# Three graph attention layers over sorted edges, then a normalised MLP

A Trainium2 kernel in Tile, and a series of changes to it. Each change is traced through the code, then its result is given.

The kernel first finds, for each of 49 blocks of 128 destination nodes, where its edges start in the sorted edge list, and keeps that, at most `E - C`, in `starts0`. Each layer runs `node_pass`, which writes the projections `xl` and `xr` and an initial `state` to DRAM, and then `edge_pass`, which takes 4608 edges per block and round. In `edge_pass` DMAs load edge data and gather source rows, TensorE forms logits and sums over one-hot matrices into PSUM, and VectorE and ScalarE keep a running maximum and rescaled softmax sums in `st`. In the first layer the same matmuls also accumulate an edge count and 96 edge-attribute sums, which go to `esum`. A final pass normalises the last layer, divides the attribute sums by the count and applies a two-layer MLP; slots and semaphores are generated from the reads and writes of each tile.

## The inputs

The reference program's inputs, by name, type and shape:

~~~text
x: float32 [6250, 128]
src: int32 [206250]
dst: int32 [206250]
edge_attr_96: float32 [206250, 96]
L0_gnn_W1l: float32 [128, 128]
L0_gnn_b1l: float32 [128]
L0_gnn_W1r: float32 [128, 128]
L0_gnn_b1r: float32 [128]
L0_gnn_a1: float32 [4, 32]
L0_gnn_c1: float32 [128]
L0_gnn_g1: float32 [128]
L0_gnn_be1: float32 [128]
L0_gnn_W2l: float32 [128, 128]
L0_gnn_b2l: float32 [128]
L0_gnn_W2r: float32 [128, 128]
L0_gnn_b2r: float32 [128]
L0_gnn_a2: float32 [4, 32]
L0_gnn_c2: float32 [128]
L0_gnn_g2: float32 [128]
L0_gnn_be2: float32 [128]
L0_gnn_W3l: float32 [128, 128]
L0_gnn_b3l: float32 [128]
L0_gnn_W3r: float32 [128, 128]
L0_gnn_b3r: float32 [128]
L0_gnn_a3: float32 [1, 128]
L0_gnn_c3: float32 [128]
L0_gnn_g3: float32 [128]
L0_gnn_be3: float32 [128]
L1_gnn_u: float32 [64, 64]
L1_gnn_W1: float32 [288, 256]
L1_gnn_b1: float32 [256]
L1_gnn_gamma: float32 [256]
L1_gnn_beta: float32 [256]
L1_gnn_W2: float32 [256, 128]
L1_gnn_b2: float32 [128]
~~~

## The kernel

This version passes the check below.

~~~python
from contextlib import ExitStack
import concourse.bass as bass
import concourse.tile as tile
from concourse import bass_isa, mybir
from concourse.bass import ds
from concourse.masks import make_identity
from concourse._compat import with_exitstack
F32 = mybir.dt.float32
I32 = mybir.dt.int32
AF = mybir.ActivationFunctionType
ALU = mybir.AluOpType
AX = mybir.AxisListType
ET = mybir.EngineType
PSUM = bass.MemoryType.PSUM
DRAM = bass.MemoryType.DRAM
P = 128
N, E, F, FE = 6250, 206250, 128, 96
NB = (N + P - 1) // P
NPAD = NB * P
G = 36
C = G * P
QT = 4
NQ = G // QT
UB = 7
NI = NB // UB
RMAX = (E + C - 1) // C
BIG = 1.0e30
EPS = 1e-5
HEADS = (4, 4, 1)
@with_exitstack
def gnn_kernel(ctx: ExitStack, tc: tile.TileContext, t, out):
    nc = tc.nc
    const = ctx.enter_context(tc.tile_pool(name="const", bufs=1))
    dram = ctx.enter_context(tc.tile_pool(name="dram", bufs=1, space=DRAM))
    ident = const.tile([P, P], F32, name="ident")
    make_identity(nc, ident)
    ones = const.tile([1, P], F32, name="ones")
    nc.vector.memset(ones, 1.0)
    negbig = const.tile([P, 1], F32, name="negbig")
    nc.vector.memset(negbig, -BIG)
    epst = const.tile([P, 1], F32, name="epst")
    nc.vector.memset(epst, EPS)
    io_row = const.tile([P, P], F32, name="io_row")
    nc.gpsimd.iota(io_row, pattern=[[1, P]], base=0, channel_multiplier=0,
                   allow_small_or_imprecise_dtypes=True)
    io_col = const.tile([P, G], F32, name="io_col")
    nc.gpsimd.iota(io_col, pattern=[[1, G]], base=0, channel_multiplier=G,
                   allow_small_or_imprecise_dtypes=True)
    tabs = const.tile([P, 3, NB], F32, name="tabs")
    nc.gpsimd.iota(tabs[:, 1, :], pattern=[[P, NB]], base=0, channel_multiplier=0,
                   allow_small_or_imprecise_dtypes=True)
    nc.gpsimd.iota(tabs[:, 2, :], pattern=[[P, NB]], base=0, channel_multiplier=1,
                   allow_small_or_imprecise_dtypes=True)
    wcat, brow, attb, attc, attr, cbc, gbc, bebc = ([] for _ in range(8))
    for l, H in enumerate(HEADS):
        k = str(l + 1)
        w = const.tile([P, 2 * F], F32, name=f"wcat{l}")
        nc.sync.dma_start(out=w[:, :F], in_=t["W" + k + "l"])
        nc.sync.dma_start(out=w[:, F:], in_=t["W" + k + "r"])
        b = const.tile([1, 2 * F], F32, name=f"brow{l}")
        nc.scalar.dma_start(out=b[:, :F], in_=t["b" + k + "l"].unsqueeze(0))
        nc.scalar.dma_start(out=b[:, F:], in_=t["b" + k + "r"].unsqueeze(0))
        a = t["a" + k].rearrange("h c -> (h c)")
        ab = const.tile([P, F], F32, name=f"attb{l}")
        nc.sync.dma_start(out=ab, in_=a.partition_broadcast(P))
        ac = const.tile([P, H], F32, name=f"attc{l}")
        nc.vector.memset(ac, 0.0)
        W = F // H
        for h in range(H):
            nc.scalar.dma_start(out=ac[h * W:(h + 1) * W, h:h + 1],
                                in_=a[h * W:(h + 1) * W].unsqueeze(1))
        ar = const.tile([P, H, P], F32, name=f"attr{l}")
        nc.vector.tensor_copy(ar, ac.unsqueeze(2).to_broadcast([P, H, P]))
        vs = []
        for v in ("c", "g", "be"):
            vb = const.tile([P, F], F32, name=f"{v}bc{l}")
            nc.sync.dma_start(out=vb, in_=t[v + k].partition_broadcast(P))
            vs.append(vb)
        for lst, x in zip((wcat, brow, attb, attc, attr, cbc, gbc, bebc), (w, b, ab, ac, ar, *vs)):
            lst.append(x)
    starts0 = const.tile([P, NB], F32, name="starts0")
    nrounds = const.tile([P, 1], I32, name="nrounds")
    with tc.tile_pool(name="rng", bufs=1) as rp, tc.tile_pool(name="rngw", bufs=2) as rw:
        PP = 125
        W = E // PP
        d2 = rp.tile([PP, W], I32, name="d2")
        nc.sync.dma_start(out=d2, in_=t["dst"].rearrange("(p w) -> p w", p=PP))
        bi = rp.tile([PP, W], I32, name="bi")
        nc.vector.tensor_scalar(bi, d2, 7, None, op0=ALU.arith_shift_right)
        bf = rp.tile([PP, W], F32, name="bf")
        nc.vector.tensor_copy(bf, bi)
        up = rp.tile([PP, W], F32, name="up")
        nc.gpsimd.iota(up, pattern=[[1, W]], base=1, channel_multiplier=W,
                       allow_small_or_imprecise_dtypes=True)
        dn = rp.tile([PP, W], F32, name="dn")
        nc.vector.tensor_scalar(dn, up, -1.0, float(E + 1), op0=ALU.mult, op1=ALU.add)
        mx = rp.tile([P, 2, NB], F32, name="mx")
        nc.vector.memset(mx, 0.0)
        for b in range(NB):
            eq = rw.tile([PP, W], F32, name="eq")
            nc.vector.tensor_scalar(eq, bf, float(b), None, op0=ALU.is_equal)
            junk = rw.tile([PP, W], F32, name="junk")
            for s, ids in ((0, up), (1, dn)):
                nc.vector.tensor_tensor_reduce(
                    out=junk, in0=eq, in1=ids, scale=1.0, scalar=0.0, op0=ALU.mult, op1=ALU.max,
                    accum_out=mx[:PP, s, b:b + 1])
        ends = rp.tile([P, 2, NB], F32, name="ends")
        nc.gpsimd.partition_all_reduce(ends.rearrange("p s b -> p (s b)"),
                                       mx.rearrange("p s b -> p (s b)"), P, bass_isa.ReduceOp.max)
        nc.vector.tensor_scalar(starts0, ends[:, 1, :], -1.0, float(E), op0=ALU.mult, op1=ALU.add)
        nc.vector.tensor_scalar(starts0, starts0, float(E - C), None, op0=ALU.min)
        ln = rp.tile([P, NB], F32, name="ln")
        nc.vector.tensor_sub(ln, ends[:, 0, :], starts0)
        lm = rp.tile([P, 1], F32, name="lm")
        nc.vector.tensor_reduce(lm, ln, AX.X, ALU.max)
        kc = rp.tile([P, RMAX], F32, name="kc")
        nc.gpsimd.iota(kc, pattern=[[C, RMAX]], base=0, channel_multiplier=0,
                       allow_small_or_imprecise_dtypes=True)
        nc.vector.tensor_scalar(kc, kc, lm, None, op0=ALU.is_lt)
        rr = rp.tile([P, 1], F32, name="rr")
        nc.vector.tensor_reduce(rr, kc, AX.X, ALU.add)
        nc.vector.tensor_scalar(rr, rr, 1.0, None, op0=ALU.max)
        nc.vector.tensor_copy(nrounds, rr)
    xl = [dram.tile([NPAD, F], F32, name=f"xl{l}") for l in range(3)]
    xr = [dram.tile([NPAD, F], F32, name=f"xr{l}") for l in range(3)]
    state = [dram.tile([NPAD, F + 2 * H], F32, name=f"state{l}") for l, H in enumerate(HEADS)]
    esum = dram.tile([NPAD, 1 + FE], F32, name="esum")
    def rows(d, b):
        return d[b * P:(b + 1) * P, :]
    def normed(pool, o, v):
        s6 = pool.tile([P, 6], F32, name="s6")
        nc.vector.bn_stats(s6, v)
        s2 = pool.tile([P, 2], F32, name="s2")
        nc.vector.bn_aggr(s2, s6)
        sd = pool.tile([P, 1], F32, name="sd")
        nc.scalar.activation(sd, s2[:, 1:2], AF.Sqrt, bias=epst)
        nc.vector.reciprocal(sd, sd)
        nc.vector.tensor_scalar(o, v, s2[:, 0:1], sd, op0=ALU.subtract, op1=ALU.mult)
    def gat_out(pool, l, b):
        H = HEADS[l]
        st = pool.tile([P, F + 2 * H], F32, name="st_in")
        nc.sync.dma_start(out=st, in_=rows(state[l], b))
        rd = pool.tile([P, H], F32, name="rd")
        nc.vector.reciprocal(rd, st[:, F:F + H])
        o = pool.tile([P, F], F32, name="o")
        nc.vector.tensor_mul(o.rearrange("p (h c) -> p h c", h=H),
                             st[:, :F].rearrange("p (h c) -> p h c", h=H),
                             rd.unsqueeze(2).to_broadcast([P, H, F // H]))
        nc.vector.tensor_add(o, o, cbc[l])
        normed(pool, o, o)
        nc.vector.tensor_mul(o, o, gbc[l])
        nc.vector.tensor_add(o, o, bebc[l])
        nc.scalar.activation(o, o, AF.Relu)
        return o
    def node_pass(l):
        H = HEADS[l]
        with tc.tile_pool(name=f"np{l}", bufs=3) as pool, \
                tc.tile_pool(name=f"npp{l}", bufs=2, space=PSUM) as pp:
            for b in range(NB):
                if l == 0:
                    h = pool.tile([P, F], F32, name="h")
                    n = min(P, N - b * P)
                    if n < P:
                        nc.vector.memset(h, 0.0)
                    nc.sync.dma_start(out=h[:n, :], in_=t["x"][b * P:b * P + n, :])
                    es = pool.tile([P, 1 + FE], F32, name="es")
                    nc.gpsimd.memset(es, 0.0)
                    nc.scalar.dma_start(out=rows(esum, b), in_=es)
                else:
                    h = gat_out(pool, l - 1, b)
                pt = pp.tile([P, P], F32, name="pt")
                nc.tensor.transpose(pt, h, ident)
                hT = pool.tile([P, P], F32, name="hT")
                nc.scalar.copy(hT, pt)
                pl = pp.tile([P, 2 * F], F32, name="pl")
                nc.tensor.matmul(pl, lhsT=hT, rhs=wcat[l], start=True, stop=False)
                nc.tensor.matmul(pl, lhsT=ones, rhs=brow[l], start=False, stop=True)
                lin = pool.tile([P, 2 * F], F32, name="lin")
                nc.scalar.copy(lin, pl)
                st = pool.tile([P, F + 2 * H], F32, name="st")
                nc.vector.tensor_copy(st[:, :F], lin[:, :F])
                nc.vector.memset(st[:, F:F + H], 1.0)
                z = pool.tile([P, F], F32, name="z")
                nc.vector.tensor_add(z, lin[:, :F], lin[:, F:])
                nc.vector.scalar_tensor_tensor(z, z, 0.2, z, op0=ALU.mult, op1=ALU.max)
                nc.vector.tensor_mul(z, z, attb[l])
                nc.vector.tensor_reduce(st[:, F + H:], z.rearrange("p (h c) -> p h c", h=H),
                                        AX.X, ALU.add)
                nc.sync.dma_start(out=rows(xl[l], b), in_=lin[:, :F])
                nc.sync.dma_start(out=rows(xr[l], b), in_=lin[:, F:])
                nc.scalar.dma_start(out=rows(state[l], b), in_=st)
    def edge_pass(l):
        H = HEADS[l]
        first = l == 0
        W = F // H
        XW = F + H + (1 + FE if first else 0)
        starts = const.tile([P, NB], F32, name=f"cur_starts{l}")
        nc.vector.tensor_copy(starts, starts0)
        rounds = nc.values_load(
            nrounds[0:1, 0:1], min_val=1, max_val=RMAX,
            skip_runtime_bounds_check_because="a count of at least one, and at most RMAX compares")
        with tc.For_i(0, rounds, 1):
            starti = const.tile([P, NB], I32, name=f"starti{l}")
            sc = const.tile([P, NB], F32, name=f"startc{l}")
            nc.vector.tensor_scalar(sc, starts, float(E - C), None, op0=ALU.min)
            nc.vector.tensor_sub(tabs[:, 0, :], starts, sc)
            nc.vector.tensor_copy(starti, sc)
            nc.vector.tensor_scalar(starts, starts, float(C), None, op0=ALU.add)
            with tc.For_i(0, NI, 1) as i, ExitStack() as s:
                big = s.enter_context(tc.tile_pool(name=f"big{l}", bufs=2))
                one = s.enter_context(tc.tile_pool(name=f"one{l}", bufs=1))
                wk = s.enter_context(tc.tile_pool(name=f"wk{l}", bufs=2))
                ps2 = s.enter_context(tc.tile_pool(name=f"ps2{l}", bufs=2, space=PSUM))
                ps1 = s.enter_context(tc.tile_pool(name=f"ps1{l}", bufs=1, space=PSUM))
                cur = one.tile([P, 3, UB], F32, name="cur")
                nc.vector.tensor_copy(cur, tabs[:, :, ds(i * UB, UB)])
                blk = ds(i * (UB * P), UB * P)
                xrb = one.tile([P, UB, F], F32, name="xrb")
                nc.scalar.dma_start(out=xrb, in_=xr[l][blk, :].rearrange("(j p) f -> p j f", p=P))
                st = one.tile([P, UB, F + 2 * H], F32, name="st")
                nc.scalar.dma_start(out=st, in_=state[l][blk, :].rearrange("(j p) f -> p j f", p=P))
                if first:
                    eas = one.tile([P, UB, 1 + FE], F32, name="eas")
                    nc.scalar.dma_start(out=eas, in_=esum[blk, :].rearrange("(j p) f -> p j f", p=P))
                for j in range(UB):
                    e0 = nc.values_load(
                        starti[0:1, ds(i * UB + j, 1)], engines=[ET.SP], min_val=0, max_val=E - C,
                        skip_runtime_bounds_check_because="the minimum with E - C of a count")
                    sidx = wk.tile([P, G], I32, name="sidx")
                    nc.sync.dma_start(out=sidx, in_=t["src"][ds(e0, C)].rearrange("(p g) -> p g", p=P))
                    dcol = wk.tile([P, G], I32, name="dcol")
                    nc.sync.dma_start(out=dcol, in_=t["dst"][ds(e0, C)].rearrange("(p g) -> p g", p=P))
                    drow = big.tile([P, C], I32, name="drow")
                    nc.sync.dma_start(out=drow, in_=t["dst"][ds(e0, C)].partition_broadcast(P))
                    xv = big.tile([P, G, XW], F32, name="xv")
                    if first:
                        nc.vector.memset(xv[:, :, F + H:F + H + 1], 1.0)
                        nc.sync.dma_start(out=xv[:, :, F + H + 1:],
                                          in_=t["ea"][ds(e0, C), :].rearrange("(p g) f -> p g f", p=P))
                    rel = wk.tile([P, G], F32, name="rel")
                    nc.vector.tensor_scalar(rel, io_col, cur[:, 0, j:j + 1], 16384.0,
                                            op0=ALU.is_lt, op1=ALU.mult)
                    dr = wk.tile([P, G], F32, name="dr")
                    nc.vector.tensor_scalar(dr, dcol, cur[:, 1, j:j + 1], None, op0=ALU.subtract)
                    nc.vector.tensor_add(rel, rel, dr)
                    onT = big.tile([P, G, P], F32, name="onT")
                    mx = wk.tile([P, H, NQ], F32, name="mx")
                    lc = ps1.tile([P, G, H], F32, name="lc")
                    dv = drow.rearrange("n (p g) -> n g p", g=G)
                    for q in range(NQ):
                        gs = slice(q * QT, (q + 1) * QT)
                        for g in range(q * QT, (q + 1) * QT):
                            nc.gpsimd.indirect_dma_start(
                                out=xv[:, g, :F], out_offset=None, in_=xl[l],
                                in_offset=bass.IndirectOffsetOnAxis(ap=sidx[:, g:g + 1], axis=0))
                        nc.vector.tensor_scalar(onT[:, gs, :], dv[:, gs, :], cur[:, 2, j:j + 1], None,
                                                op0=ALU.is_equal)
                        neg = wk.tile([P, QT * P], F32, name="neg")
                        nc.scalar.activation(neg, onT[:, gs, :].rearrange("n g p -> n (g p)"), AF.Identity,
                                             bias=negbig, scale=BIG)
                        zp = ps2.tile([P, QT * P], F32, name="zp")
                        nc.tensor.matmul(zp, lhsT=xrb[:, j, :],
                                         rhs=onT[:, gs, :].rearrange("n g p -> n (g p)"),
                                         start=True, stop=False)
                        for g in range(QT):
                            nc.tensor.matmul(zp[:, g * P:(g + 1) * P], lhsT=xv[:, q * QT + g, :F], rhs=ident,
                                             start=False, stop=g == QT - 1)
                        zs = wk.tile([P, QT * P], F32, name="zs")
                        nc.scalar.mul(zs, zp, 0.2)
                        nc.vector.tensor_max(zs, zs, zp)
                        for g in range(QT):
                            nc.tensor.matmul(lc[:, q * QT + g, :], lhsT=zs[:, g * P:(g + 1) * P], rhs=attc[l],
                                             start=True, stop=True)
                        for h in range(H):
                            lr = ps2.tile([P, QT * P], F32, name="lr")
                            nc.tensor.matmul(lr, lhsT=attr[l][:, h, :], rhs=zs, start=True, stop=True)
                            junk = wk.tile([P, QT * P], F32, name="junk")
                            nc.vector.tensor_tensor_reduce(
                                out=junk, in0=lr, in1=neg, scale=1.0, scalar=-BIG, op0=ALU.add,
                                op1=ALU.max, accum_out=mx[:, h, q:q + 1])
                    mo = st[:, j, F + H:]
                    mn = wk.tile([P, H], F32, name="mn")
                    nc.vector.tensor_reduce(mn, mx, AX.X, ALU.max)
                    nc.vector.tensor_max(mn, mn, mo)
                    sca = wk.tile([P, H], F32, name="sca")
                    nc.vector.tensor_sub(sca, mo, mn)
                    nc.scalar.activation(sca, sca, AF.Exp)
                    nc.vector.tensor_copy(mo, mn)
                    me = ps1.tile([P, G, H], F32, name="me")
                    for g in range(G):
                        nc.tensor.matmul(me[:, g, :], lhsT=onT[:, g, :], rhs=mn, start=True, stop=True)
                    ls = wk.tile([P, G, H], F32, name="ls")
                    nc.scalar.copy(ls, lc)
                    nc.vector.tensor_sub(ls, ls, me)
                    nc.vector.tensor_scalar(ls, ls, 0.0, None, op0=ALU.min)
                    nc.scalar.activation(xv[:, :, F:F + H], ls, AF.Exp)
                    acc = ps1.tile([P, XW], F32, name="acc")
                    for q in range(NQ):
                        gs = slice(q * QT, (q + 1) * QT)
                        on = wk.tile([P, QT, P], F32, name="on")
                        nc.vector.tensor_tensor(
                            on, io_row.unsqueeze(1).to_broadcast([P, QT, P]),
                            rel[:, gs].unsqueeze(2).to_broadcast([P, QT, P]), op=ALU.is_equal)
                        xh = xv[:, gs, :F].rearrange("p g (h c) -> p g h c", h=H)
                        nc.vector.tensor_mul(xh, xh, xv[:, gs, F:F + H].unsqueeze(3).to_broadcast([P, QT, H, W]))
                        for g in range(QT):
                            k = q * QT + g
                            nc.tensor.matmul(acc, lhsT=on[:, g, :], rhs=xv[:, k, :], start=k == 0, stop=k == G - 1)
                    sa = st[:, j, :F].rearrange("p (h c) -> p h c", h=H)
                    nc.vector.tensor_mul(sa, sa, sca.unsqueeze(2).to_broadcast([P, H, W]))
                    nc.vector.tensor_mul(st[:, j, F:F + H], st[:, j, F:F + H], sca)
                    nc.vector.tensor_add(st[:, j, :F + H], st[:, j, :F + H], acc[:, :F + H])
                    if first:
                        nc.vector.tensor_add(eas[:, j, :], eas[:, j, :], acc[:, F + H:])
                nc.scalar.dma_start(out=state[l][blk, :].rearrange("(j p) f -> p j f", p=P), in_=st)
                if first:
                    nc.scalar.dma_start(out=esum[blk, :].rearrange("(j p) f -> p j f", p=P), in_=eas)
    for l in range(3):
        node_pass(l)
        edge_pass(l)
    fin = ctx.enter_context(tc.tile_pool(name="fin", bufs=1))
    wf = ctx.enter_context(tc.tile_pool(name="wf", bufs=3))
    pf = ctx.enter_context(tc.tile_pool(name="pf", bufs=2, space=PSUM))
    HID = 256
    w1x = fin.tile([F, HID], F32, name="w1x")
    nc.sync.dma_start(out=w1x, in_=t["mW1"][0:F, :])
    w1e = fin.tile([FE, HID], F32, name="w1e")
    nc.sync.dma_start(out=w1e, in_=t["mW1"][F:F + FE, :])
    w1u = fin.tile([64, HID], F32, name="w1u")
    nc.sync.dma_start(out=w1u, in_=t["mW1"][F + FE:, :])
    w2 = fin.tile([P, 2, F], F32, name="w2")
    nc.sync.dma_start(out=w2, in_=t["mW2"].rearrange("(k p) f -> p k f", p=P))
    b2 = fin.tile([1, F], F32, name="b2")
    nc.sync.dma_start(out=b2, in_=t["mb2"].unsqueeze(0))
    cols = fin.tile([P, 3, 2], F32, name="cols")
    for k, v in enumerate(("mb1", "gamma", "beta")):
        nc.scalar.dma_start(out=cols[:, k, :], in_=t[v].rearrange("(k p) -> p k", p=P))
    u0 = fin.tile([64, 1], F32, name="u0")
    nc.scalar.dma_start(out=u0, in_=t["u"][0, :].unsqueeze(1))
    ub = fin.tile([P, 2], F32, name="ub")
    for k in range(2):
        pu = pf.tile([P, 1], F32, name="pu", bufs=1)
        nc.tensor.matmul(pu, lhsT=w1u[:, k * P:(k + 1) * P], rhs=u0, start=True, stop=True)
        nc.vector.tensor_add(ub[:, k:k + 1], pu, cols[:, 0, k:k + 1])
    x1 = fin.tile([P, NB, F], F32, name="x1")
    x1T = fin.tile([F, NPAD], F32, name="x1T")
    eT = fin.tile([FE, NPAD], F32, name="eT")
    for b in range(NB):
        n = min(P, N - b * P)
        o = gat_out(wf, 2, b)
        xb = wf.tile([P, F], F32, name="xb")
        if n < P:
            nc.vector.memset(xb, 0.0)
        nc.sync.dma_start(out=xb[:n, :], in_=t["x"][b * P:b * P + n, :])
        nc.vector.tensor_add(o, o, xb)
        normed(wf, x1[:, b, :], o)
        pt = pf.tile([P, P], F32, name="pt")
        nc.tensor.transpose(pt, x1[:, b, :], ident)
        nc.scalar.copy(x1T[:, b * P:(b + 1) * P], pt)
        es = wf.tile([P, 1 + FE], F32, name="es_in")
        nc.sync.dma_start(out=es, in_=rows(esum, b))
        ct = wf.tile([P, 1], F32, name="ct")
        nc.vector.tensor_scalar(ct, es[:, 0:1], 1.0, None, op0=ALU.max)
        nc.vector.reciprocal(ct, ct)
        nc.vector.tensor_scalar(es[:, 1:], es[:, 1:], ct, None, op0=ALU.mult)
        pe = pf.tile([FE, P], F32, name="pt")
        nc.tensor.transpose(pe, es[:, 1:], ident)
        nc.scalar.copy(eT[:, b * P:(b + 1) * P], pe)
    CW = 512
    NC = (N + CW - 1) // CW
    hT = fin.tile([P, 2, NPAD], F32, name="hT")
    stats = fin.tile([P, 2, NC, 6], F32, name="stats")
    for k in range(2):
        ks = slice(k * P, (k + 1) * P)
        for c in range(NC):
            ns = slice(c * CW, min((c + 1) * CW, N))
            w = ns.stop - ns.start
            ph = pf.tile([P, CW], F32, name="ph")
            nc.tensor.matmul(ph[:, :w], lhsT=w1x[:, ks], rhs=x1T[:, ns], start=True, stop=False)
            nc.tensor.matmul(ph[:, :w], lhsT=w1e[:, ks], rhs=eT[:, ns], start=False, stop=True)
            nc.scalar.activation(hT[:, k, ns], ph[:, :w], AF.Identity, bias=ub[:, k:k + 1])
            nc.vector.bn_stats(stats[:, k, c, :], hT[:, k, ns])
        mv = wf.tile([P, 2], F32, name="mv")
        nc.vector.bn_aggr(mv, stats[:, k, :, :].rearrange("p c s -> p (c s)"))
        sg = wf.tile([P, 2], F32, name="sg")
        nc.scalar.activation(sg[:, 0:1], mv[:, 1:2], AF.Sqrt, bias=epst)
        nc.vector.reciprocal(sg[:, 0:1], sg[:, 0:1])
        nc.vector.tensor_mul(sg[:, 0:1], sg[:, 0:1], cols[:, 1, k:k + 1])
        nc.vector.tensor_mul(sg[:, 1:2], mv[:, 0:1], sg[:, 0:1])
        nc.vector.tensor_sub(sg[:, 1:2], cols[:, 2, k:k + 1], sg[:, 1:2])
        for c in range(NC):
            ns = slice(c * CW, min((c + 1) * CW, N))
            nc.scalar.activation(hT[:, k, ns], hT[:, k, ns], AF.Relu, bias=sg[:, 1:2], scale=sg[:, 0:1])
    for b in range(NB):
        n = min(P, N - b * P)
        bs = slice(b * P, b * P + n)
        po = pf.tile([P, F], F32, name="po")
        for k in range(2):
            nc.tensor.matmul(po[:n, :], lhsT=hT[:, k, bs], rhs=w2[:, k, :], start=k == 0, stop=False)
        nc.tensor.matmul(po[:n, :], lhsT=ones[:, :n], rhs=b2, start=False, stop=True)
        y = wf.tile([P, F], F32, name="y")
        if n < P:
            nc.vector.memset(y, 0.0)
        nc.vector.tensor_add(y[:n, :], po[:n, :], x1[:n, b, :])
        normed(wf, y, y)
        nc.sync.dma_start(out=out[bs, :], in_=y[:n, :])
_INS = {"x": "x", "src": "src", "dst": "dst", "edge_attr_96": "ea", "L1_gnn_u": "u", "L1_gnn_W1": "mW1",
        "L1_gnn_b1": "mb1", "L1_gnn_gamma": "gamma", "L1_gnn_beta": "beta", "L1_gnn_W2": "mW2",
        "L1_gnn_b2": "mb2"}
for _k in "123":
    for _v in ("W%sl", "b%sl", "W%sr", "b%sr", "a%s", "c%s", "g%s", "be%s"):
        _INS["L0_gnn_" + _v % _k] = _v % _k
def kernel(**inputs):
    import numpy as _np
    import concourse.bacc as _bacc
    import concourse.tile as _tile
    from concourse import mybir as _mybir
    from concourse.bass_utils import run_bass_kernel_spmd as _run
    nc = _bacc.Bacc("TRN2", target_bir_lowering=False, num_devices=1)
    arrays, aps = {}, {}
    for name, short in _INS.items():
        a = _np.ascontiguousarray(inputs[name])
        arrays[f"in_{short}_dram"] = a
        aps[short] = nc.dram_tensor(f"in_{short}_dram", a.shape, _mybir.dt.from_np(a.dtype),
                                    kind="ExternalInput").ap()
    out = nc.dram_tensor("out_0_dram", (N, F), _mybir.dt.from_np(_np.dtype("float32")),
                         kind="ExternalOutput").ap()
    with _tile.TileContext(nc) as tc:
        gnn_kernel(tc, aps, out)
    r = _run(nc, [arrays], core_ids=[0])
    return r.results[0]["out_0_dram"]
~~~

## The check

Each version is built for the chip and then run in the instruction-level simulator with its race detector on. The run must end, and the outputs must be finite and agree with the reference within bounds. A version can fail by a data race (a PSUM bank conflict among them), a semaphore race, a deadlock, NaN or inf, wrong values, a read of memory that it has not written, or a refusal by the build. The simulator fills memory that was never written with NaN and refuses most reads of bytes that still belong to an earlier tile. Tile gives a tile its slot at its first write; tiles of one tag take their slots in the order in which the code first writes them, while other ready work may be reordered; a deadlock over slots is found when the kernel is built.

## Change 1, to the kernel above

~~~diff
--- before.py
+++ after.py
@@ -357,14 +357,14 @@
         pt = pf.tile([P, P], F32, name="pt")
         nc.tensor.transpose(pt, x1[:, b, :], ident)
         nc.scalar.copy(x1T[:, b * P:(b + 1) * P], pt)
-        es = wf.tile([P, 1 + FE], F32, name="es_in")
+        es = wf.tile([P, FE + 1], F32, name="es_in")
         nc.sync.dma_start(out=es, in_=rows(esum, b))
         ct = wf.tile([P, 1], F32, name="ct")
-        nc.vector.tensor_scalar(ct, es[:, 0:1], 1.0, None, op0=ALU.max)
+        nc.vector.tensor_scalar(ct, es[:, FE:], 1.0, None, op0=ALU.max)
         nc.vector.reciprocal(ct, ct)
-        nc.vector.tensor_scalar(es[:, 1:], es[:, 1:], ct, None, op0=ALU.mult)
+        nc.vector.tensor_scalar(es[:, :FE], es[:, :FE], ct, None, op0=ALU.mult)
         pe = pf.tile([FE, P], F32, name="pt")
-        nc.tensor.transpose(pe, es[:, 1:], ident)
+        nc.tensor.transpose(pe, es[:, :FE], ident)
         nc.scalar.copy(eT[:, b * P:(b + 1) * P], pe)
     CW = 512
     NC = (N + CW - 1) // CW
~~~

The final pass now takes the count from the last column of the es_in tile and the 96 edge sums from its first FE columns, where it read column 0 and the rest. Two things are to be checked: whether column FE of the esum rows written by edge_pass holds the count, and whether es[:, :FE] holds the edge-attribute sums in the order of the rows of w1e.

In the first layer `nc.vector.memset(xv[:, :, F + H:F + H + 1], 1.0)` puts the constant one at column 132 of `xv`, and the DMA from `t["ea"]` fills columns 133 to 228. The matmuls into `acc` keep that order, and `nc.vector.tensor_add(eas[:, j, :], eas[:, j, :], acc[:, F + H:])` adds columns 132 to 228 to columns 0 to 96 of `eas`, which is stored to `esum`. Column 0 of a row is therefore the count, and column FE = 96 is the sum of attribute 95. `ct` becomes the reciprocal of that sum, raised to at least 1.0, and not of the count.

The slice `es[:, :FE]` covers columns 0 to 95, which are the count and then attributes 0 to 94. After the transpose, row 0 of `eT` is the scaled count and row r is attribute r - 1. `w1e` holds one row of `mW1` per attribute, in the order of `ea`, and the matmul into `ph` pairs row with row. All 96 pairs are shifted by one and wrongly divided. The shapes still agree, so the kernel builds and its output has wrong values.

Verdict: it gives wrong values.

Result: the version gave wrong values.

~~~text
output 0 (6250, 128): relative error 6.112e-01 (under 2e-2 is asked for); farthest at (5625, 23): -3.2725436687469482 for 0.4832119047641754
~~~

## Change 2, to the kernel above

~~~diff
--- before.py
+++ after.py
@@ -124,7 +124,7 @@
     xl = [dram.tile([NPAD, F], F32, name=f"xl{l}") for l in range(3)]
     xr = [dram.tile([NPAD, F], F32, name=f"xr{l}") for l in range(3)]
     state = [dram.tile([NPAD, F + 2 * H], F32, name=f"state{l}") for l, H in enumerate(HEADS)]
-    esum = dram.tile([NPAD, 1 + FE], F32, name="esum")
+    esum = dram.tile([NPAD, FE + 1], F32, name="esum")
     def rows(d, b):
         return d[b * P:(b + 1) * P, :]
     def normed(pool, o, v):
@@ -163,7 +163,7 @@
                     if n < P:
                         nc.vector.memset(h, 0.0)
                     nc.sync.dma_start(out=h[:n, :], in_=t["x"][b * P:b * P + n, :])
-                    es = pool.tile([P, 1 + FE], F32, name="es")
+                    es = pool.tile([P, FE + 1], F32, name="es")
                     nc.gpsimd.memset(es, 0.0)
                     nc.scalar.dma_start(out=rows(esum, b), in_=es)
                 else:
@@ -193,7 +193,7 @@
         H = HEADS[l]
         first = l == 0
         W = F // H
-        XW = F + H + (1 + FE if first else 0)
+        XW = F + H + first
         starts = const.tile([P, NB], F32, name=f"cur_starts{l}")
         nc.vector.tensor_copy(starts, starts0)
         rounds = nc.values_load(
@@ -220,7 +220,7 @@
                 st = one.tile([P, UB, F + 2 * H], F32, name="st")
                 nc.scalar.dma_start(out=st, in_=state[l][blk, :].rearrange("(j p) f -> p j f", p=P))
                 if first:
-                    eas = one.tile([P, UB, 1 + FE], F32, name="eas")
+                    eas = one.tile([P, UB, FE + 1], F32, name="eas")
                     nc.scalar.dma_start(out=eas, in_=esum[blk, :].rearrange("(j p) f -> p j f", p=P))
                 for j in range(UB):
                     e0 = nc.values_load(
@@ -232,11 +232,12 @@
                     nc.sync.dma_start(out=dcol, in_=t["dst"][ds(e0, C)].rearrange("(p g) -> p g", p=P))
                     drow = big.tile([P, C], I32, name="drow")
                     nc.sync.dma_start(out=drow, in_=t["dst"][ds(e0, C)].partition_broadcast(P))
+                    if first:
+                        ea = big.tile([P, G, FE], F32, name="ea")
+                        nc.sync.dma_start(out=ea, in_=t["ea"][ds(e0, C), :].rearrange("(p g) f -> p g f", p=P))
                     xv = big.tile([P, G, XW], F32, name="xv")
                     if first:
-                        nc.vector.memset(xv[:, :, F + H:F + H + 1], 1.0)
-                        nc.sync.dma_start(out=xv[:, :, F + H + 1:],
-                                          in_=t["ea"][ds(e0, C), :].rearrange("(p g) f -> p g f", p=P))
+                        nc.vector.memset(xv[:, :, F + H:], 1.0)
                     rel = wk.tile([P, G], F32, name="rel")
                     nc.vector.tensor_scalar(rel, io_col, cur[:, 0, j:j + 1], 16384.0,
                                             op0=ALU.is_lt, op1=ALU.mult)
@@ -295,6 +296,7 @@
                     nc.vector.tensor_scalar(ls, ls, 0.0, None, op0=ALU.min)
                     nc.scalar.activation(xv[:, :, F:F + H], ls, AF.Exp)
                     acc = ps1.tile([P, XW], F32, name="acc")
+                    eac = ps1.tile([P, FE], F32, name="eac") if first else None
                     for q in range(NQ):
                         gs = slice(q * QT, (q + 1) * QT)
                         on = wk.tile([P, QT, P], F32, name="on")
@@ -306,12 +308,16 @@
                         for g in range(QT):
                             k = q * QT + g
                             nc.tensor.matmul(acc, lhsT=on[:, g, :], rhs=xv[:, k, :], start=k == 0, stop=k == G - 1)
+                            if first:
+                                nc.tensor.matmul(eac, lhsT=on[:, g, :], rhs=ea[:, k, :], start=k == 0,
+                                                 stop=k == G - 1)
                     sa = st[:, j, :F].rearrange("p (h c) -> p h c", h=H)
                     nc.vector.tensor_mul(sa, sa, sca.unsqueeze(2).to_broadcast([P, H, W]))
                     nc.vector.tensor_mul(st[:, j, F:F + H], st[:, j, F:F + H], sca)
                     nc.vector.tensor_add(st[:, j, :F + H], st[:, j, :F + H], acc[:, :F + H])
                     if first:
-                        nc.vector.tensor_add(eas[:, j, :], eas[:, j, :], acc[:, F + H:])
+                        nc.vector.tensor_add(eas[:, j, :FE], eas[:, j, :FE], eac)
+                        nc.vector.tensor_add(eas[:, j, FE:], eas[:, j, FE:], acc[:, F + H:])
                 nc.scalar.dma_start(out=state[l][blk, :].rearrange("(j p) f -> p j f", p=P), in_=st)
                 if first:
                     nc.scalar.dma_start(out=esum[blk, :].rearrange("(j p) f -> p j f", p=P), in_=eas)
@@ -357,14 +363,14 @@
         pt = pf.tile([P, P], F32, name="pt")
         nc.tensor.transpose(pt, x1[:, b, :], ident)
         nc.scalar.copy(x1T[:, b * P:(b + 1) * P], pt)
-        es = wf.tile([P, 1 + FE], F32, name="es_in")
+        es = wf.tile([P, FE + 1], F32, name="es_in")
         nc.sync.dma_start(out=es, in_=rows(esum, b))
         ct = wf.tile([P, 1], F32, name="ct")
-        nc.vector.tensor_scalar(ct, es[:, 0:1], 1.0, None, op0=ALU.max)
+        nc.vector.tensor_scalar(ct, es[:, FE:], 1.0, None, op0=ALU.max)
         nc.vector.reciprocal(ct, ct)
-        nc.vector.tensor_scalar(es[:, 1:], es[:, 1:], ct, None, op0=ALU.mult)
+        nc.vector.tensor_scalar(es[:, :FE], es[:, :FE], ct, None, op0=ALU.mult)
         pe = pf.tile([FE, P], F32, name="pt")
-        nc.tensor.transpose(pe, es[:, 1:], ident)
+        nc.tensor.transpose(pe, es[:, :FE], ident)
         nc.scalar.copy(eT[:, b * P:(b + 1) * P], pe)
     CW = 512
     NC = (N + CW - 1) // CW
~~~

The edge attributes move from xv into a tile ea with its own PSUM accumulator eac, and the count moves to the last column of esum. Two things are to be checked: whether lc, me, acc and eac fit in PSUM beside the two buffers each of zp and lr, and whether every writer and reader of esum puts the count at column FE.

`zp` and `lr` are [P, 512] in F32, 2048 bytes or one bank each, and `ps2` holds two of each: 4 banks. In `ps1`, `lc` and `me` take 576 bytes, `acc` 532 and `eac` 384, each padded to a bank: 4 more. PSUM has 8 banks, and the pools of `node_pass` are closed by then. The Trainium skill's page "PSUM — Partial Sum Buffer" says a starting matmul clears written-bits only in its own bank, so the interleaved groups of 36 matmuls in `acc` and `eac` do not disturb each other.

`es` clears all 97 columns of `esum`. The ones now fill `xv[:, :, F + H:]`, a single column, so `acc[:, F + H:]` is the count and is added to `eas[:, j, FE:]`; `eac` is added to `eas[:, j, :FE]`. The final pass reads `es[:, FE:]` as the count and `es[:, :FE]` as the sums, so all sides agree.

In `big`, `xv` shrinks from 36 × 229 × 4 = 32976 bytes to 19152 and `ea` adds 13824, the same sum, so SBUF still has room.

Verdict: it passes the check.

Result: the version passed the check.

## Change 3, on top of change 2

~~~diff
--- before.py
+++ after.py
@@ -194,7 +194,7 @@
         first = l == 0
         W = F // H
         XW = F + H + first
-        starts = const.tile([P, NB], F32, name=f"cur_starts{l}")
+        starts = const.tile([P, NB], F32, name=f"starts{l}")
         nc.vector.tensor_copy(starts, starts0)
         rounds = nc.values_load(
             nrounds[0:1, 0:1], min_val=1, max_val=RMAX,
@@ -267,8 +267,7 @@
                             nc.tensor.matmul(zp[:, g * P:(g + 1) * P], lhsT=xv[:, q * QT + g, :F], rhs=ident,
                                              start=False, stop=g == QT - 1)
                         zs = wk.tile([P, QT * P], F32, name="zs")
-                        nc.scalar.mul(zs, zp, 0.2)
-                        nc.vector.tensor_max(zs, zs, zp)
+                        nc.scalar.activation(zs, zp, AF.Prelu, alpha=0.2)
                         for g in range(QT):
                             nc.tensor.matmul(lc[:, q * QT + g, :], lhsT=zs[:, g * P:(g + 1) * P], rhs=attc[l],
                                              start=True, stop=True)
~~~

The per-layer copy of starts0 is named f"starts{l}", and one Prelu activation with alpha=0.2 replaces the scaling and maximum that made zs. Two things are to be checked: whether Prelu on zp gives the larger of zp and 0.2 times zp, and whether each tile named f"starts{l}" has a slot in const apart from any tile still to be read.

The removed lines wrote 0.2 times `zp` to `zs` and took the larger of that and `zp`. The new activation passes `alpha=0.2` and no scale or bias. The Trainium skill's page "ScalarE: Activation LUTs" describes Parametric ReLU as choosing slope 1.0 or the instruction's `alpha`. A non-negative value is at least 0.2 times itself, and a negative one is below it, so the two forms give the same `zs`.

`const` has `bufs=1`, and its tiles pass no tag, so the name is the tag. At l = 0 the name f"starts{l}" is "starts0", already used by `starts0 = const.tile([P, NB], F32, name="starts0")`. That tile took the tag's only slot when `tensor_scalar` first wrote it.

The slot is given back after the last read of `starts0`. Its readers include `nc.vector.tensor_copy(starts, starts0)`, once in each of three layers. The copy at l = 0 is also the first write of the new tile, so it needs that slot. It waits for a release that itself waits for this copy. Two live tiles need the one slot, and the build ends in a deadlock.

Verdict: it deadlocks.

Result: the version deadlocked.

~~~text
DeadlockException: Deadlock detected!
Tile starts0_1667 (needed by I-1668, InstTensorCopy from kernel.py::198) is waiting for a slot of tag 'starts0' (without tag= or offset=, a tile's tag is its name) of pool 'const' (bufs=1); all of that tag's slots are held by starts0_141.
If the tiles on a line above must be live at the same time, raise bufs= for their tag or give some of them another tag.
  line 433, in kernel: with _tile.TileContext(nc) as tc:
~~~
